# A change to a kernel

A Trainium2 kernel in raw Bass. Each change is traced through the code before it is run; then its result is given, and at the end why.

## The inputs

From the reference program:

~~~python
kernel_name = 'mk_recurrent_d1_jaxref_r8_4da4af'
~~~

The reference program's inputs, by name, type and shape:

~~~text
L0_attn_x: float32 [8, 512, 128]
L0_attn_Wkqv: float32 [4, 128, 384]
L0_attn_Wm1: float32 [4, 128, 256]
L0_attn_bm1: float32 [4, 256]
L0_attn_Wm2: float32 [4, 128, 128]
L0_attn_bm2: float32 [4, 128]
L0_attn_gn_g: float32 [4, 128]
L0_attn_gn_b: float32 [4, 128]
L0_attn_Wf1: float32 [4, 128, 256]
L0_attn_bf1: float32 [4, 256]
L0_attn_Wf2: float32 [4, 256, 128]
L0_attn_bf2: float32 [4, 128]
L0_attn_ln_g: float32 [4, 128]
L0_attn_ln_b: float32 [4, 128]
L0_ffn_gate_w: float32 [128, 8]
L0_ffn_w1: float32 [8, 128, 512]
L0_ffn_b1: float32 [8, 512]
L0_ffn_w2: float32 [8, 512, 128]
L0_ffn_b2: float32 [8, 128]
~~~

## The kernel

This version passes the check below. Parts that the changes do not touch are left out, as marked.

~~~python
import concourse.bass as bass
from concourse import mybir
from contextlib import ExitStack
def retention_moe_kernel(nc, x, Wkqv, Wm1, bm1, Wm2, bm2, gn_g, gn_b, Wf1, bf1, Wf2, bf2, ln_g, ln_b,
                         gate_w, w1, b1, w2, b2, row_floor, out):
    f32 = mybir.dt.float32
    f32r = mybir.dt.float32r
    i32 = mybir.dt.int32
    u32 = mybir.dt.uint32
    ALU = mybir.AluOpType
    ACT = mybir.ActivationFunctionType
    AX = mybir.AxisListType.X
    B, S, D = x.shape
    L = Wkqv.shape[0]
    E, FF = w1.shape[0], w1.shape[2]
    P = 128
    C = S // P
    KF = FF // P
    NT = B * C
# ... lines 20 to 32 left out
    with ctx:
        def sb(name, shape, dt=f32):
            return ctx.enter_context(nc.sbuf_tensor(name, shape, dt))
        def sem(name):
            return ctx.enter_context(nc.semaphore(name))
        pair = ctx.enter_context(nc.psum_tensor("pair", [P, 2, 512], f32))
        bank = {k: ctx.enter_context(nc.psum_tensor(f"bank{k}", [P, 512], f32)) for k in range(2, 8)}
        x_sb = sb("x_sb", [P, NT, D])
        xn = sb("xn", [P, NT, ROW])
        htok = sb("htok", [P, NT, H1])
        hT = sb("hT", [P, B, S])
        moe_w1 = sb("moe_w1", [P, E, FF + KF])
# ... lines 45 to 49 left out
        all_f1 = sb("all_f1", [P, L, 2 * D])
# ... lines 51 to 54 left out
        NPAR = 9
        GATE_B, VAL_B, W2_B, GN_G, GN_B, F_B, LN_G, LN_B = 0, 1, 2, 3, 4, 5, 7, 8
        all_par = sb("all_par", [P, L, NPAR])
        ident = sb("ident", [P, P])
        causal = sb("causal", [P, P])
        before = sb("before", [P, P])
# ... lines 61 to 65 left out
        q_sb = sb("q_sb", [P, S])
        A_sb = sb("A_sb", [P, C, P])
        S_sb = sb("S_sb", [P, C - 1, H1])
        u_sb = sb("u_sb", [P, C, D])
        uT_h = sb("uT_h", [P, S], f32r)
        uT_l = sb("uT_l", [P, S], f32r)
        y_h = sb("y_h", [P, S], f32r)
# ... lines 73 to 79 stand in the diff
        rs2 = sb("rs2", [P, C])
        rs3 = sb("rs3", [P, C])
        ln_st = sb("ln_st", [P, 2, C, 6])
        ln_mv = sb("ln_mv", [P, 2, C, 2])
        ln_ve = sb("ln_ve", [P, 2, C])
        ln_rs = sb("ln_rs", [P, 2, C])
        ln_nb = sb("ln_nb", [P, 2, C])
        x_st = sb("x_st", [P, NT, 6])
        x_mv = sb("x_mv", [P, NT, 2])
        x_ve = sb("x_ve", [P, NT])
        x_rs = sb("x_rs", [P, NT])
# ... lines 91 to 94 left out
        gn_m = sb("gn_m", [P, 2])
        gn_nv = sb("gn_nv", [P, 1])
        gn_ve = sb("gn_ve", [P, 1])
        gn_rs = sb("gn_rs", [P, 1])
        gn_sc = sb("gn_sc", [P, 1])
        gn_d = sb("gn_d", [P, 1])
        gn_bi = sb("gn_bi", [P, 1])
# ... lines 102 to 154 left out
        ln_shift = sem("ln_shift")
# ... lines 156 to 164 left out
        scattered = sem("scattered")
        pe_S, pe_q, pe_A, pe_u, pe_uT = sem("pe_S"), sem("pe_q"), sem("pe_A"), sem("pe_u"), sem("pe_uT")
        pe_g, pe_a, pe_w2, pe_gn, pe_f1 = sem("pe_g"), sem("pe_a"), sem("pe_w2"), sem("pe_gn"), sem("pe_f1")
        pe_z, pe_zT = sem("pe_z"), sem("pe_zT")
        S_part, S_done, q_done, A_done = sem("S_part"), sem("S_done"), sem("q_done"), sem("A_done")
        u_chain, u_done, uT_done = sem("u_chain"), sem("u_done"), sem("uT_done")
        gg_done, th_done, gt_done, act_done = sem("gg_done"), sem("th_done"), sem("gt_done"), sem("act_done")
        gs_chain, gs_done = sem("gs_chain"), sem("gs_done")
        gn_chain, gn_var, gn_rstd, gn_affine = sem("gn_chain"), sem("gn_var"), sem("gn_rstd"), sem("gn_affine")
        gn_done, y_done, G_done = sem("gn_done"), sem("y_done"), sem("G_done")
        z_half, part_made = sem("z_half"), sem("part_made")
        uT_split, y_high, y_split = sem("uT_split"), sem("y_high"), sem("y_split")
        z_done, hg_done, htok_done, hT_done = sem("z_done"), sem("hg_done"), sem("htok_done"), sem("hT_done")
# ... lines 178 to 181 left out
        pe_xt, xtT_done, pe_h, h_done = sem("pe_xt"), sem("xtT_done"), sem("pe_h"), sem("h_done")
# ... lines 183 to 185 left out
        e_s, e_last, dve_out = sem("e_s"), sem("e_last"), sem("dve_out")
        out_done = sem("out_done")
        block = ctx.enter_context(nc.Block())
        def need(eng, s, v):
            if not isinstance(v, int) or v > 0:
                eng.wait_ge(s, v)
# ... lines 192 to 197 left out
        def at(l, t, late, width, count):
            b, l = (t - late) % width, l + (t - late) // width
            if isinstance(l, int) and (l < 0 or l * width + b >= count):
                return None
            return l * width + b, b, l
        LB = L * B
# ... lines 204 to 207 left out
        EARLY, LATE = range(2)
        PLACES = [(s, place) for s in range(B - 1, LB) for place in (EARLY, LATE)
                  if not (place == EARLY and s in (B, B + 7, B + 14))][:TURNS]
        assert len(PLACES) == TURNS
        def turn(l, t, place):
            at_ = (l * B + t, place)
            return PLACES.index(at_) if at_ in PLACES else None
        def turns_before(l, t, place):
            return sum(p < (l * B + t, place) for p in PLACES)
# ... lines 217 to 236 stand in the diff
                sp.dma_start(x_sb[:, b * C:(b + 1) * C, :],
                             x[b].rearrange("(c p) d -> p c d", p=P)).then_inc(x_in[b], 16)
            load_x(0)
# ... lines 240 to 250 left out
            sp.dma_start(all_f1[:, :, :], Wf1.rearrange("l p f -> p l f")).then_inc(f1_in, 16)
# ... lines 252 to 260 left out
            sp.dma_start(slots[:, :, 0:H1],
                         fill.unsqueeze(1).broadcast_to([P, TILES, H1])).then_inc(filled_out, 16)
# ... lines 263 to 271 left out
            sp.wait_ge(scattered, 16 * NT)
# ... lines 273 to 293 left out
            for b in range(B):
                sp.dma_start(y_tok[:, b, :].rearrange("p (c d) -> p c d", c=C),
                             y_rows[b * S:(b + 1) * S, :].rearrange("(c p) d -> p c d", p=P)).then_inc(y_in[b], 16)
# ... lines 297 to 300 left out
            for i in range(2):
                sp.wait_ge(dve_out, B + i)
                half = slice(i * S // 2, (i + 1) * S // 2)
                sp.dma_start(out[LAST_B, half].rearrange("(c p) d -> p c d", p=P),
                             y_tok[:, LAST_B, half].rearrange("p (c d) -> p c d", c=C // 2)).then_inc(out_done, 16)
            sp.wait_ge(out_done, 16 * (B + 1))
        @block.gpsimd
        def _(pool):
# ... lines 309 to 323 left out
            pool.memset(htok[:, :, D:H1], 1.0).then_inc(col_made, 1)
# ... lines 325 to 332 left out
            def ln_pow(k, b):
                pool.wait_ge(ln_var, k + 1)
                pool.tensor_tensor(ln_rs[:, b % 2, :], ln_ve[:, b % 2, :], half_neg[:, :], ALU.pow)\
                    .then_inc(ln_rstd, 1)
# ... lines 337 to 343 left out
            def split(whole, high, low):
# ... lines 345 to 347 left out
                pool.tensor_tensor(low, whole, high, ALU.subtract).then_inc(part_made, 1)
# ... lines 349 to 352 left out
            def split_f1(l):
                split(all_f1[:, l, :], f1_parts[:, l, 0, :], f1_parts[:, l, 1, :])
# ... lines 355 to 358 left out
            assert sum(map(sum, SCATTERS.values())) == NT
            def scatter(l, t, place):
                if not (l == 0 and t in SCATTERS):
                    return
                start = sum(sum(SCATTERS[k]) for k in SCATTERS if k < t) + sum(SCATTERS[t][:place])
                if start == 0 and SCATTERS[t][place]:
                    pool.wait_ge(slots_found, 1)
                    pool.wait_ge(filled_out, 32)
                    pool.wait_ge(half_set, 1)
                for k in range(start, start + SCATTERS[t][place]):
                    pool.indirect_dma_start(x_slots[:, :], bass.IndirectOffsetOnAxis(ap=pos[:, k:k + 1], axis=0),
# ... lines 370 to 403 stand in the diff
                if j is None or j < TILE_LAG:
                    return
                i = j - TILE_LAG
                if i == 0:
                    pool.wait_ge(info_in, 16)
                pool.wait_ge(yt_done, i + 1)
                pool.tensor_scalar(yt[ring(i)][:, :], yt[ring(i)][:, :], slot_info[:, i, 1:2], None, ALU.mult)\
                    .then_inc(yt_weighed, 1)
                pool.wait_ge(yt_weighed, i + 1)
                pool.indirect_dma_start(y_rows[:, :],
                                        bass.IndirectOffsetOnAxis(ap=slot_info[:, i, 0:1].bitcast(i32), axis=0),
                                        yt[ring(i)][:, :], None).then_inc(yt_out[ring(i)], 16)
# ... lines 416 to 427 left out
        def _(act):
            act.dma_start(wkqv_sb, Wkqv.rearrange("l p f -> p l f")).then_inc(kqv_in, 16)
            for b in range(B + 1):
                if b < B:
                    act.wait_ge(x_shift, b + 1)
                    for c in range(C - 1):
                        k = b * C + c
                        last = act.activation(xn[:, k, 0:D], x_sb[:, k, :], ACT.Identity, bias=x_nb[:, k:k + 1],
                                              scale=x_rs[:, k:k + 1])
                    last.then_inc(xn_done, 1)
                if b:
                    act.wait_ge(pe_xT, b)
                    act.activation(hT[:, b - 1, :], pair[:, (b - 1) % 2, :], ACT.Copy).then_inc(xT_done, 1)
# ... lines 441 to 445 left out
            def tile_gelu(j):
                if j is not None and 1 <= j <= TILES:
                    i = j - 1
                    act.wait_ge(pe_h, i + 1)
                    need(act, pe_y, i)
                    for k in range(KF):
                        last = act.activation(h_T[:, k * P:(k + 1) * P], bank[5][:, k * P:(k + 1) * P], ACT.Gelu,
                                              bias=w1_t[ring(i)][:, FF + k:FF + k + 1])
                    last.then_inc(h_done, 1)
            def gate(l, t):
                if w := at(l, t, 1, B, LB):
                    n, b, li = w
                    if n == 0:
                        act.wait_ge(par_done, 1)
                    act.wait_ge(pe_g, n + 1)
                    act.activation(th_sb[:, :], bank[3][:, :], ACT.Tanh, bias=all_par[:, li, GATE_B:GATE_B + 1],
                                   scale=0.5).then_inc(th_done, 1)
                    act.activation(gg_sb[:, :], bank[3][:, :], ACT.Identity, bias=all_par[:, li, GATE_B:GATE_B + 1],
                                   scale=0.5).then_inc(gg_done, 1)
            def layernorm(l, t):
                if w := at(l, t, 3, B, LB):
                    n, b, _ = w
                    act.wait_ge(z_half, n + 1)
                    for c in range(C // 2, C):
                        last = act.activation(zhat[:, b % 2, c, :], bank[7][:, c * D:(c + 1) * D], ACT.Identity,
# ... lines 471 to 477 stand in the diff
                act.wait_ge(y_in[b], 16)
                act.activation(th_y[:, b * C:(b + 1) * C, 0:D], y_tok[:, b, :].rearrange("p (c d) -> p c d", c=C),
                               ACT.Tanh).then_inc(e_th, 1)
            def queries(l, t):
                if w := at(l, t, 0, B, LB):
                    act.wait_ge(pe_q, w[0] + 1)
# ... lines 484 to 535 stand in the diff
            loaded = {}
            def ln_stats(k, b):
                for c in range(C):
                    last = dve.bn_stats(ln_st[:, b % 2, c, :], bank[7][:, c * D:(c + 1) * D])
                last.then_inc(ln_chain, 1)
            def ln_moments(k, b):
                dve.wait_ge(ln_chain, 2 * k + 1)
                for c in range(C):
                    last = dve.bn_aggr(ln_mv[:, b % 2, c, :], ln_st[:, b % 2, c, :])
                last.then_inc(ln_chain, 1)
                dve.wait_ge(ln_chain, 2 * k + 2)
                dve.tensor_scalar(ln_ve[:, b % 2, :], ln_mv[:, b % 2, :, 1], EPS, None, ALU.add)\
                    .then_inc(ln_var, 1)
            def ln_shifts(k, b):
                dve.wait_ge(ln_rstd, k + 1)
                dve.scalar_tensor_tensor(ln_nb[:, b % 2, :], ln_mv[:, b % 2, :, 0], -1.0, ln_rs[:, b % 2, :],
                                         ALU.mult, ALU.mult).then_inc(ln_shift, 1)
# ... lines 553 to 564 left out
            for b in range(B + 1):
# ... lines 566 to 571 left out
                if b:
                    dve.wait_ge(x_rstd, b)
                    dve.scalar_tensor_tensor(x_nb[:, of_last], x_mv[:, of_last, 0], -1.0, x_rs[:, of_last],
                                             ALU.mult, ALU.mult).then_inc(x_shift, 1)
# ... lines 576 to 580 left out
                if b:
                    k = b * C - 1
                    dve.wait_ge(x_shift, b)
                    dve.tensor_scalar(xn[:, k, 0:D], x_sb[:, k, :], x_rs[:, k:k + 1], x_nb[:, k:k + 1],
                                      ALU.mult, ALU.add).then_inc(xn_last, 1)
                if b < B:
                    dve.wait_ge(x_chain, chained)
                    dve.tensor_scalar(x_ve[:, of_b], x_mv[:, of_b, 1], EPS, None, ALU.add).then_inc(x_var, 1)
# ... lines 589 to 599 left out
            dve.tensor_copy(all_par[:, :, LN_B], rowsT[:, R_LB:R_LB + L]).then_inc(par_done, 1)
# ... lines 601 to 615 left out
            def shift_logits():
# ... lines 617 to 620 left out
                dve.tensor_tensor(r_c[:, :, :], r_lg[:, :, :], over_e(r_mx[:, :]), ALU.subtract).then_inc(r_shift, 1)
# ... lines 622 to 627 left out
            def expert_weight():
# ... lines 629 to 631 left out
                dve.tensor_scalar(xn[:, :, H1 + 1], weight[:, :], 0.5, None, ALU.mult).then_inc(half_set, 1)
# ... lines 633 to 664 left out
            def silu_y(b):
                dve.wait_ge(e_th, b + 1)
                y = y_tok[:, b, :].rearrange("p (c d) -> p c d", c=C)
                dve.scalar_tensor_tensor(y, tokens(th_y, b), 1.0, y, ALU.add, ALU.mult).then_inc(e_silu, 1)
            def outputs(bs):
                for b in bs:
                    dve.wait_ge(e_silu, b + 1)
                    dve.wait_ge(htok_done, LB - B + b + 1)
                    y = y_tok[:, b, :].rearrange("p (c d) -> p c d", c=C)
                    dve.tensor_tensor(y, y, tokens(htok, b), ALU.mult).then_inc(e_s, 1)
                for b in bs:
                    dve.wait_ge(e_s, b + 1)
                    y = y_tok[:, b, :].rearrange("p (c d) -> p c d", c=C)
                    dve.tensor_tensor(y, y, tokens(x_sb, b), ALU.add).then_inc(dve_out, 1)
            def prepare_last():
# ... lines 680 to 683 left out
                dve.tensor_tensor(tokens(th_y, LAST_B), y, over_c(all_lg), ALU.mult).then_inc(e_last, 1)
                dve.wait_ge(e_last, 1)
                dve.tensor_tensor(y, y, over_c(all_lb), ALU.mult).then_inc(e_last, 1)
                dve.wait_ge(e_last, 2)
                dve.tensor_tensor(y, y, tokens(x_sb, LAST_B), ALU.add).then_inc(e_last, 1)
            def finish_last():
                for i in range(2):
                    half = slice(i * C // 2, (i + 1) * C // 2)
                    y = y_tok[:, LAST_B, :].rearrange("p (c d) -> p c d", c=C)[:, half, :]
                    g = tokens(th_y, LAST_B)[:, half, :]
                    dve.wait_ge((z_half, z_done)[i], LB)
                    dve.wait_ge(e_last, 3 + i)
                    dve.tensor_tensor(g, zhat[:, LAST_B % 2, half, :], g, ALU.mult).then_inc(e_last, 1)
                    dve.wait_ge(e_last, 4 + i)
                    dve.tensor_tensor(y, y, g, ALU.add).then_inc(dve_out, 1)
            def split_u(l, t):
                if w := at(l, t, 0, B, LB):
                    dve.wait_ge(uT_done, w[0] + 1)
                    dve.tensor_tensor(uT_l[:, :], bank[2][:, :], uT_h[:, :], ALU.subtract).then_inc(uT_split, 1)
            def gn_moments(l, t):
                if w := at(l, t, 1, B, LB):
                    n, b, _ = w
                    dve.wait_ge(pe_gn, n + 1)
                    dve.tensor_copy(gn_m[:, :], bank[3][:, 0:2]).then_inc(gn_chain, 1)
                    dve.wait_ge(gn_chain, n * 4 + 1)
                    dve.scalar_tensor_tensor(gn_nv[:, :], gn_m[:, 0:1], gn_m[:, 0:1], gn_m[:, 1:2],
                                             ALU.mult, ALU.subtract).then_inc(gn_chain, 1)
                    dve.wait_ge(gn_chain, n * 4 + 2)
# ... lines 712 to 718 stand in the diff
                    dve.tensor_copy(S_sb[:, 0, :], pair[:, 1, 0:H1]).then_inc(S_part, 1)
                    for c in range(1, C - 1):
# ... lines 721 to 748 stand in the diff
                    dve.wait_ge(pe_a, n + 1)
                    if n == 0:
# ... lines 751 to 756 stand in the diff
                if w := at(l, t, 0, B, LB):
                    n, b, _ = w
                    dve.wait_ge(pe_u, n + 1)
                    if isinstance(n, int) and n == 0:
# ... lines 761 to 765 left out
                    dve.scalar_tensor_tensor(two(rs2), row_sum, -1.0, two(rs1), ALU.mult, ALU.max)\
# ... lines 767 to 770 left out
                    dve.tensor_tensor(u_sb[:, :, :].rearrange("p (k c) d -> p k c d", k=2), u_pair[:, :, :, 0:D],
                                      rs3[:, :].rearrange("p (k c) -> p k c", k=2).unsqueeze(3)
                                      .broadcast_to([P, 2, C // 2, D]), ALU.mult).then_inc(u_done, 1)
                if w := at(l, t, 1, B, LB):
                    n, b, li = w
# ... lines 776 to 779 left out
                    dve.wait_ge(gs_chain, n * 3 + 2)
                    dve.tensor_tensor(gs[:, 0:1], gs_mv[:, 0:1], all_par[:, li, W2_B:W2_B + 1], ALU.add)\
                        .then_inc(gs_chain, 1)
# ... lines 783 to 790 stand in the diff
                    gelu_bias()
                    count_tokens()
                if first and t == 2:
                    find_slots()
# ... lines 795 to 844 stand in the diff
                    return
                i = j - TILE_LAG
                bias = moe_b2[:, bass.ds(loaded[place_], 1), :].rearrange("p a f -> p (a f)")
                need(dve, yt_out[ring(i)], 16 * rounds(i))
                dve.wait_ge(pe_y, i + 1)
                dve.tensor_tensor(yt[ring(i)][:, :], bank[5][:, 0:D], bias, ALU.add).then_inc(yt_done, 1)
            def tile_expert(l, t, place_):
                j = turn(l, t, place_)
                if j is not None and j >= TILE_LAG:
                    i = j - TILE_LAG
                    loaded[place_] = dve.value_load(tile_e[0:1, i:i + 1], min_val=0, max_val=E - 1)
            def tile_in(l, t, place_):
                j = turn(l, t, place_)
                if j is not None and j < TILES:
                    dve.wait_ge(pe_xt, j + 1)
                    need(dve, pe_h, j)
                    dve.tensor_copy(xtT[:, :], bank[4][:, 0:P]).then_inc(xtT_done, 1)
            steps(dve, step, L, B, LAG)
        @block.tensor
        def _(pe):
            mm = nc.tensor.matmul
# ... lines 866 to 872 left out
            def products(l):
# ... lines 874 to 877 left out
                mm(dst[:, D:3 * D], src[:, 2 * D:3 * D], wm1_sb[:, l, :], start=True, stop=True).then_inc(pe_prod, 1)
# ... lines 879 to 889 left out
            for b in range(B):
# ... lines 891 to 910 left out
                if b == B - 1:
                    pe.wait_ge(rows_in, 16 * 8)
                    pe.transpose(bank[6][:, 0:NROWS], rows[:, :], ident[0:NROWS, 0:NROWS]).then_inc(pe_rows, 1)
# ... lines 914 to 934 left out
            def tile_front(l, t, place, gelu_read):
# ... lines 936 to 938 left out
                if 1 <= j <= TILES:
                    i = j - 1
                    pe.wait_ge(w1_in[ring(i)], 16 * (rounds(i) + 1))
                    pe.wait_ge(xtT_done, i + 1)
# ... lines 943 to 947 left out
                if j < TILES:
                    pe.wait_ge(xt_in[ring(j)], 16 * (rounds(j) + 1))
                    need(pe, xtT_done, j)
                    pe.wait_ge(G_done, gelu_read)
                    pe.transpose(bank[4][:, 0:P], xt[ring(j)][:, :], ident[:, :]).then_inc(pe_xt, 1)
            def parts_product(dst, weights, cols, high, low, done):
                mm(dst[:, :], weights[:, 0, cols], high[:, :], start=True, stop=False)
                mm(dst[:, :], weights[:, 1, cols], high[:, :], start=False, stop=False)
                mm(dst[:, :], weights[:, 0, cols], low[:, :], start=False, stop=True).then_inc(done, 1)
# ... lines 957 to 980 stand in the diff
                    n, b, _ = w
                    pe.wait_ge(z_done, n + 1)
                    for c in range(C):
                        last = pe.transpose(bank[7][:, c * P:(c + 1) * P], zhat[:, b % 2, c, :], ident[:, :])
                    last.then_inc(pe_zT, 1)
            def u_by_feature(l, t):
                if w := at(l, t, 0, B, LB):
                    n, b, _ = w
                    pe.wait_ge(u_done, n + 1)
                    need(pe, act_done, n)
                    for c in range(C):
# ... lines 992 to 998 stand in the diff
                        pe.wait_ge(z_done, n)
                    if n == 0:
                        pe.wait_ge(fb_done, 1)
                        pe.wait_ge(f2_in, 16)
# ... lines 1003 to 1009 stand in the diff
            def means(l, t):
                if w := at(l, t, 1, B, LB):
                    n, b, _ = w
                    pe.wait_ge(gs_done, n + 1)
                    need(pe, G_done, 2 * n)
                    pe.wait_ge(gg_done, n + 1)
                    mm(bank[3][:, 0:2], mean_of[:, :], gs[:, :], start=True, stop=True).then_inc(pe_gn, 1)
            def step(l, t):
                first = l == 0
                start = first and t == 0
                tile_expert(l, t, EARLY)
                tile_expert(l, t, LATE)
                if w := at(l, t, 0, B, LB):
                    n, b, li = w
                    tok = (lambda c: xn[:, b * C + c, 0:H1]) if first else (lambda c: htok[:, b * C + c, :])
                    if not first:
                        pe.wait_ge(htok_done, n - B + 1)
                        pe.wait_ge(hT_done, n - B + 1)
                    need(pe, u_done, n)
                    for c in range(C - 1):
                        last = mm(pair[:, 1, c * H1:(c + 1) * H1], tok(c)[:, 0:D], tok(c), start=True, stop=True)
                    last.then_inc(pe_S, 1)
# ... lines 1032 to 1037 stand in the diff
                    if b == 0:
                        pe.wait_ge(part_made, parts_made("w", li))
                    need(pe, gn_chain, 4 * n - 3)
                    parts_product(bank[3], all_w[:, li], slice(D, 2 * D), uT_h, uT_l, pe_g)
                    parts_product(bank[2], all_w[:, li], slice(0, D), uT_h, uT_l, pe_a)
                n2 = l * B + t - 2
                tile_back(l, t, EARLY)
                if w := at(l, t, 0, B, LB):
                    n, b, _ = w
                    pe.wait_ge(q_done, n + 1)
                    for c in range(C):
                        at_c = slice(c * P, (c + 1) * P)
                        last = mm(pair[:, 0, at_c], hT[:, b, at_c], q_sb[:, at_c], start=True, stop=True)
                    last.then_inc(pe_A, 1)
                    if start:
                        logits(L + 1)
                if first and t == 1:
                    pe.wait_ge(r_shift, 2)
# ... lines 1056 to 1069 stand in the diff
                    pe.wait_ge(A_done, n + 1)
                    pe.wait_ge(S_done, n + 1)
                    for c in range(C):
                        dst = pair[:, c // 2, (c % 2) * H1:(c % 2 + 1) * H1]
                        last = mm(dst, A_sb[:, c, :], tok(c), start=True, stop=c == 0)
                        if c:
                            last = mm(dst, q_sb[:, c * P:(c + 1) * P], S_sb[:, c - 1, :], start=False, stop=True)
# ... lines 1077 to 1080 left out
                if w := at(l, t, 1, B, LB):
                    n, b, li = w
# ... lines 1083 to 1085 left out
                    need(pe, gn_done, n)
                    mm(bank[6][:, :], all_w2[:, li, :], gg_sb[:, :], start=True, stop=True).then_inc(pe_w2, 1)
                if first and t == 1:
                    pe.wait_ge(rows_done, 1)
                    pe.wait_ge(f1_in, 16)
                    for i in range(2 * L):
                        last = mm(bank[7][:, i:i + 1], all_f1[:, i // 2, i % 2 * D:(i % 2 + 1) * D],
                                  rowsT[:, R_BF2 + i // 2:R_BF2 + i // 2 + 1], start=True, stop=True)
                    pe.wait_ge(bias1_in, 16)
# ... lines 1095 to 1105 stand in the diff
            steps(pe, step, L, B, LAG)
_INS = ['L0_attn_x', 'L0_attn_Wkqv', 'L0_attn_Wm1', 'L0_attn_bm1', 'L0_attn_Wm2', 'L0_attn_bm2', 'L0_attn_gn_g',
        'L0_attn_gn_b', 'L0_attn_Wf1', 'L0_attn_bf1', 'L0_attn_Wf2', 'L0_attn_bf2', 'L0_attn_ln_g', 'L0_attn_ln_b',
        'L0_ffn_gate_w', 'L0_ffn_w1', 'L0_ffn_b1', 'L0_ffn_w2', 'L0_ffn_b2']
def kernel(**inputs):
# ... lines 1111 to 1120 left out
    B, S, D = inputs['L0_attn_x'].shape
# ... lines 1122 to 1128 left out
~~~

## The check

Each version is built for the chip and then run in the instruction-level simulator with its race detector on. The run must end, and the outputs must be finite and agree with the reference within bounds. A version can fail by a data race, a semaphore race, a deadlock, NaN or inf, wrong values, a read of memory that it has not written, or a refusal by the build. The simulator fills memory that was never written with NaN and refuses most reads of bytes that still belong to an earlier tile.

## Change 1, to the kernel above

~~~diff
--- before.py
+++ after.py
@@ -73,7 +73,7 @@
         y_l = sb("y_l", [P, S], f32r)
         gg_sb = sb("gg_sb", [P, S])
         th_sb = sb("th_sb", [P, S])
-        y_sb = sb("y_sb", [P, S])
+        y_sb = sb("y_sb", [P, 2, S])
         G_sb = sb("G_sb", [P, 2, S])
         zhat = sb("zhat", [P, 2, C, D])
         rs1 = sb("rs1", [P, C])
@@ -217,20 +217,18 @@
         def turned(count):
             return min(count, TILES)
         def parted(l, t):
-            return turn(l, t, EARLY) is not None and l > 0
+            return 0 < l < L
         def parted_steps(l, t):
             return sum(parted(k // B, k % B) for k in range(l * B + t + 1))
-        def halves(l, t):
-            return (0, 1) if parted(l, t) else (1, 0)
         def ring(i):
             return i % RING
         def rounds(i):
             return i // RING
         LAST_B = B - 1
         LAST_LAYER = LB - B
-        TANH_AT = {LB - 2: (0, 1, 2), LB - 1: (3, 4, 5), LB: (6, 7)}
-        SILU_AT = {LB - 2: (0, 1, 2), LB - 1: (3, 4, 5), LB: (6, 7)}
-        OUT_AT = {LB - 1: (0, 1, 2), LB: (3,), LB + 1: (4, 5)}
+        TANH_AT = {LB - 2: (0, 1), LB - 1: (2, 3), LB: (4, 5), LB + 1: (6, 7)}
+        SILU_AT = {LB - 2: (0, 1), LB - 1: (2, 3), LB: (4, 5), LB + 1: (6, 7)}
+        OUT_AT = {LB - 1: (0,), LB: (1, 2), LB + 1: (3, 4), LB + 2: (5,)}
         @block.sync
         def _(sp):
             def load_x(b):
@@ -370,34 +368,30 @@
                                             xn[:, k, :], None).then_inc(scattered, 16)
             def step(l, t):
                 first = l == 0
+                scatter(l, t, 0)
+                if w := at(l, t, 3, B, LB):
+                    ln_pow(w[0], w[1])
+                tile_rows(l, t, EARLY)
+                scatter(l, t, 1)
                 w = at(l, t, 3, B, LB)
                 if w and w[0] != LB - 1:
                     n, b, li = w
-                    if n < LAST_LAYER:
-                        pool.wait_ge(pe_zT, n + 1)
-                    else:
-                        pool.wait_ge(z_done, n + 1)
-                    pool.tensor_tensor(zhat[:, b % 2, :, :], zhat[:, b % 2, :, :],
+                    rows_b = htok[:, b * C:(b + 1) * C, 0:D]
+                    pool.wait_ge(z_done, n + 1)
+                    pool.tensor_tensor(rows_b, zhat[:, b % 2, :, :],
                                        all_lg[:, li, :].unsqueeze(1).broadcast_to([P, C, D]), ALU.mult)\
                         .then_inc(hg_done, 1)
                     pool.wait_ge(hg_done, n + 1)
-                    pool.tensor_tensor(htok[:, b * C:(b + 1) * C, 0:D], zhat[:, b % 2, :, :],
+                    pool.tensor_tensor(rows_b, rows_b,
                                        all_lb[:, li, :].unsqueeze(1).broadcast_to([P, C, D]), ALU.add)\
                         .then_inc(htok_done, 1)
-                tile_rows(l, t, EARLY)
-                scatter(l, t, 0)
                 if first and t == B - 1:
-                    for k in range(1, L - 1):
+                    for k in range(1, L):
                         split_f1(k)
                 tile_rows(l, t, LATE)
                 if w := at(l, t, 1, B, LB):
                     pool.wait_ge(gn_var, w[0] + 1)
                     pool.tensor_tensor(gn_rs[:, :], gn_ve[:, :], half_neg[:, 0:1], ALU.pow).then_inc(gn_rstd, 1)
-                scatter(l, t, 1)
-                if w := at(l, t, 2, B, LB):
-                    ln_pow(w[0], w[1])
-                if first and t == B - 1:
-                    split_f1(L - 1)
                 scatter(l, t, 2)
             def tile_rows(l, t, place):
                 j = turn(l, t, place)
@@ -471,7 +465,7 @@
                                               bias=ln_nb[:, b % 2, c:c + 1], scale=ln_rs[:, b % 2, c:c + 1])
                     last.then_inc(z_done, 1)
             def late_turn_before(l, t):
-                if turn(l, t, EARLY) is not None or l * B + t == 0:
+                if l * B + t == 0:
                     return None
                 return turn(l, t - 1, LATE) if t else turn(l - 1, B - 1, LATE)
             def tanh_y(b):
@@ -484,52 +478,44 @@
                     act.activation(q_sb[:, :], pair[:, 0, :], ACT.Copy).then_inc(q_done, 1)
             def step(l, t):
                 first = l == 0
-                ends = l == L
-                if not first or t < 2:
-                    queries(l, t)
+                tile_gelu(late_turn_before(l, t))
+                if w := at(l, t, 2, B, LB):
+                    n = w[0]
+                    act.wait_ge(gn_affine, n + 1)
+                    act.activation(y_sb[:, n % 2, :], bank[6][:, :], ACT.Identity, bias=gn_bi[:, :],
+                                   scale=gn_sc[:, :]).then_inc(gn_done, 1)
+                queries(l, t)
                 if parted(l, t):
-                    w = at(l, t, 2, B, LB)
-                    act.wait_ge(y_done, w[0] + 1)
-                    act.activation(y_h[:, :], y_sb[:, :], ACT.Copy).then_inc(y_high, 1)
-                if not parted(l, t):
-                    gate(l, t)
-                layernorm(l, t)
-                tile_gelu(late_turn_before(l, t))
-                if parted(l, t):
-                    gate(l, t)
+                    n = l * B + t - 2
+                    act.wait_ge(y_done, n + 1)
+                    act.activation(y_h[:, :], y_sb[:, n % 2, :], ACT.Copy).then_inc(y_high, 1)
+                gate(l, t)
                 if first and t == 1:
                     act.wait_ge(r_shift, 1)
                     act.activation(r_a[:, :, :], r_c[:, :, :], ACT.Exp).then_inc(r_exp, 1)
+                layernorm(l, t)
                 tile_gelu(turn(l, t, EARLY))
                 if w := at(l, t, 2, B, LB):
                     if w[0] == 0:
                         act.wait_ge(fb_done, 1)
-                    for i, k in enumerate(halves(l, t)):
-                        act.wait_ge(pe_f1, w[0] * 2 + i + 1)
+                    for k in range(2):
+                        act.wait_ge(pe_f1, w[0] * 2 + k + 1)
                         act.activation(G_sb[:, k, :], bank[3 + k][:, :], ACT.Gelu,
                                        bias=all_par[:, w[2], F_B + k:F_B + k + 1]).then_inc(G_done, 1)
+                if l * B + t in TANH_AT:
+                    if l * B + t == LB - 2:
+                        act.wait_ge(scattered, 16 * NT)
+                    for b in TANH_AT[l * B + t]:
+                        tanh_y(b)
                 w = at(l, t, 3, B, LB)
                 if w and w[0] < LAST_LAYER:
                     n, b, li = w
                     act.wait_ge(pe_zT, n + 1)
                     act.activation(hT[:, b, :], bank[7][:, :], ACT.Identity, bias=all_par[:, li, LN_B:LN_B + 1],
                                    scale=all_par[:, li, LN_G:LN_G + 1]).then_inc(hT_done, 1)
-                if l * B + t in TANH_AT:
-                    if l * B + t == LB - 2:
-                        act.wait_ge(scattered, 16 * NT)
-                    for b in TANH_AT[l * B + t]:
-                        tanh_y(b)
                 if w := at(l, t, 0, B, LB):
                     act.wait_ge(pe_uT, w[0] + 1)
                     act.activation(uT_h[:, :], bank[2][:, :], ACT.Copy).then_inc(uT_done, 1)
-                if first and 1 <= t < B - 1:
-                    queries(l, t + 1)
-                if w := at(l, t, 1, B, LB):
-                    act.wait_ge(gn_affine, w[0] + 1)
-                    act.activation(y_sb[:, :], bank[6][:, :], ACT.Identity, bias=gn_bi[:, :],
-                                   scale=gn_sc[:, :]).then_inc(gn_done, 1)
-                if turn(l + (t + 1) // B, (t + 1) % B, EARLY) is not None:
-                    tile_gelu(turn(l, t, LATE))
             steps(act, step, L, B, LAG)
         @block.vector
         def _(dve):
@@ -712,7 +698,17 @@
                     dve.tensor_scalar(gn_ve[:, :], gn_nv[:, :], -1.0, EPS, ALU.mult, ALU.add).then_inc(gn_var, 1)
             def step(l, t):
                 first = l == 0
-                ends = l == L
+                s = l * B + t
+                if w := at(l, t, 2, B, LB):
+                    n, b, li = w
+                    dve.wait_ge(gn_rstd, n + 1)
+                    dve.tensor_tensor(gn_sc[:, :], gn_rs[:, :], all_par[:, li, GN_G:GN_G + 1], ALU.mult)\
+                        .then_inc(gn_chain, 1)
+                    dve.tensor_tensor(gn_d[:, :], all_par[:, li, W2_B:W2_B + 1], gn_m[:, 0:1], ALU.subtract)\
+                        .then_inc(gn_chain, 1)
+                    dve.wait_ge(gn_chain, n * 4 + 4)
+                    dve.scalar_tensor_tensor(gn_bi[:, :], gn_d[:, :], gn_sc[:, :], all_par[:, li, GN_B:GN_B + 1],
+                                             ALU.mult, ALU.add).then_inc(gn_affine, 1)
                 if w := at(l, t, 0, B, LB):
                     n, b, _ = w
                     dve.wait_ge(pe_S, n + 1)
@@ -721,28 +717,29 @@
                         dve.wait_ge(S_part, n * (C - 2) + c)
                         dve.tensor_tensor(S_sb[:, c, :], pair[:, 1, c * H1:(c + 1) * H1], S_sb[:, c - 1, :], ALU.add)\
                             .then_inc(S_part if c < C - 2 else S_done, 1)
-                tile_out(l, t, EARLY)
-                if parted(l, t):
-                    dve.wait_ge(y_high, parted_steps(l, t))
-                    dve.tensor_tensor(y_l[:, :], y_sb[:, :], y_h[:, :], ALU.subtract).then_inc(y_split, 1)
+                if w := at(l, t, 2, B, LB):
+                    n, b, _ = w
+                    dve.wait_ge(gn_done, n + 1)
+                    dve.tensor_tensor(y_sb[:, n % 2, :], y_sb[:, n % 2, :], hT[:, b, :], ALU.add).then_inc(y_done, 1)
                 if first and t == 1:
                     choose_expert()
                 if first and t == 2:
                     count_tiles()
-                if w := at(l, t, 0, B, LB):
-                    n, b, _ = w
-                    dve.wait_ge(pe_A, n + 1)
-                    dve.tensor_tensor(A_sb[:, :, :], pair[:, 0, :].rearrange("p (c i) -> p c i", c=C),
-                                      causal[:, :].unsqueeze(1).broadcast_to([P, C, P]), ALU.mult)\
-                        .then_inc(A_done, 1)
+                if parted(l, t):
+                    n = s - 2
+                    dve.wait_ge(y_high, parted_steps(l, t))
+                    dve.tensor_tensor(y_l[:, :], y_sb[:, n % 2, :], y_h[:, :], ALU.subtract).then_inc(y_split, 1)
+                if w := at(l, t, 3, B, LB):
+                    dve.wait_ge(pe_z, w[0] + 1)
+                    ln_stats(w[0], w[1])
+                    ln_moments(w[0], w[1])
+                tile_out(l, t, EARLY)
                 if w := at(l, t, 1, B, LB):
                     n, b, _ = w
                     dve.wait_ge(gg_done, n + 1)
                     dve.wait_ge(th_done, n + 1)
                     dve.scalar_tensor_tensor(gg_sb[:, :], th_sb[:, :], 1.0, gg_sb[:, :], ALU.add, ALU.mult)\
                         .then_inc(gt_done, 1)
-                if not first:
-                    tile_in(l, t, EARLY)
                 if w := at(l, t, 1, B, LB):
                     n, b, li = w
                     dve.wait_ge(gt_done, n + 1)
@@ -751,6 +748,24 @@
                         dve.wait_ge(par_done, 1)
                     dve.scalar_tensor_tensor(gg_sb[:, :], bank[2][:, :], all_par[:, li, VAL_B:VAL_B + 1], gg_sb[:, :],
                                              ALU.add, ALU.mult).then_inc(act_done, 1)
+                if w := at(l, t, 0, B, LB):
+                    n, b, _ = w
+                    dve.wait_ge(pe_A, n + 1)
+                    dve.tensor_tensor(A_sb[:, :, :], pair[:, 0, :].rearrange("p (c i) -> p c i", c=C),
+                                      causal[:, :].unsqueeze(1).broadcast_to([P, C, P]), ALU.mult)\
+                        .then_inc(A_done, 1)
+                tile_in(l, t, EARLY)
+                if w := at(l, t, 3, B, LB):
+                    n, b, _ = w
+                    ln_shifts(n, b)
+                    need(dve, htok_done, n - 1)
+                    dve.wait_ge(ln_shift, n + 1)
+                    for c in range(C // 2):
+                        last = dve.tensor_scalar(zhat[:, b % 2, c, :], bank[7][:, c * D:(c + 1) * D],
+                                                 ln_rs[:, b % 2, c:c + 1], ln_nb[:, b % 2, c:c + 1], ALU.mult, ALU.add)
+                    last.then_inc(z_half, 1)
+                if s == LB + 2:
+                    finish_last()
                 if first and t == 1:
                     expert_weight()
                 tile_expert(l, t, LATE)
@@ -783,8 +798,6 @@
                     dve.wait_ge(gs_chain, n * 3 + 3)
                     dve.scalar_tensor_tensor(gs[:, 1:2], gs[:, 0:1], gs[:, 0:1], gs_mv[:, 1:2], ALU.mult, ALU.add)\
                         .then_inc(gs_done, 1)
-                if first:
-                    tile_in(l, t, EARLY)
                 if first and t == 0:
                     shift_logits()
                 if first and t == 1:
@@ -795,50 +808,15 @@
                 if first and t == 3:
                     find_experts()
                 tile_out(l, t, LATE)
-                for stage in (gn_moments, split_u) if first and 2 <= t < B - 1 else (split_u, gn_moments):
-                    stage(l, t)
-                if l * B + t in (LB - 1, LB + 1):
-                    outputs(OUT_AT[l * B + t])
-                if l * B + t == LB + 1:
+                gn_moments(l, t)
+                split_u(l, t)
+                for b in SILU_AT.get(s, ()):
+                    silu_y(b)
+                outputs(OUT_AT.get(s, ()))
+                if s == LB + 1:
                     prepare_last()
-                if w := at(l, t, 2, B, LB):
-                    dve.wait_ge(pe_z, w[0] + 1)
-                    ln_stats(w[0], w[1])
-                if w := at(l, t, 1, B, LB):
-                    n, b, li = w
-                    dve.wait_ge(gn_rstd, n + 1)
-                    dve.tensor_tensor(gn_sc[:, :], gn_rs[:, :], all_par[:, li, GN_G:GN_G + 1], ALU.mult)\
-                        .then_inc(gn_chain, 1)
-                    dve.tensor_tensor(gn_d[:, :], all_par[:, li, W2_B:W2_B + 1], gn_m[:, 0:1], ALU.subtract)\
-                        .then_inc(gn_chain, 1)
-                    dve.wait_ge(gn_chain, n * 4 + 4)
-                    dve.scalar_tensor_tensor(gn_bi[:, :], gn_d[:, :], gn_sc[:, :], all_par[:, li, GN_B:GN_B + 1],
-                                             ALU.mult, ALU.add).then_inc(gn_affine, 1)
-                if w := at(l, t, 2, B, LB):
-                    ln_moments(w[0], w[1])
-                if l * B + t == LB + 1:
-                    outputs((LAST_B - 1,))
                 tile_in(l, t, LATE)
-                if w := at(l, t, 1, B, LB):
-                    n, b, _ = w
-                    dve.wait_ge(gn_done, n + 1)
-                    dve.tensor_tensor(y_sb[:, :], y_sb[:, :], hT[:, b, :], ALU.add).then_inc(y_done, 1)
                 tile_expert(l + (t + 1) // B, (t + 1) % B, EARLY)
-                if w := at(l, t, 2, B, LB):
-                    n, b, _ = w
-                    ln_shifts(n, b)
-                    need(dve, htok_done, n - 1)
-                    dve.wait_ge(ln_shift, n + 1)
-                    for c in range(C // 2):
-                        last = dve.tensor_scalar(zhat[:, b % 2, c, :], bank[7][:, c * D:(c + 1) * D],
-                                                 ln_rs[:, b % 2, c:c + 1], ln_nb[:, b % 2, c:c + 1], ALU.mult, ALU.add)
-                    last.then_inc(z_half, 1)
-                for b in SILU_AT.get(l * B + t, ()):
-                    silu_y(b)
-                if l * B + t == LB:
-                    outputs(OUT_AT[LB])
-                if l * B + t == LB + 1:
-                    finish_last()
             def tile_out(l, t, place_):
                 j = turn(l, t, place_)
                 if j is None or j < TILE_LAG:
@@ -957,24 +935,23 @@
             def gelu_first(l, t, i):
                 if w := at(l, t, 2, B, LB):
                     n, b, li = w
-                    k = halves(l, t)[i]
+                    k = i
                     if parted(l, t):
-                        if b in (0, 7):
+                        if b == 0 or l * B + t == B:
                             pe.wait_ge(part_made, parts_made("f1", li))
                         pe.wait_ge(y_split, parted_steps(l, t))
                     else:
                         pe.wait_ge(y_done, n + 1)
                     need(pe, G_done, 2 * n)
                     if k == 0:
-                        need(pe, gg_done, n + 2 if not (isinstance(n, int) and n + 2 > LB) else LB)
+                        need(pe, gg_done, min(n + 2, LB))
                     else:
-                        if l:
-                            need(pe, xtT_done, turned(turns_before(l, t, LATE)))
+                        need(pe, xtT_done, turned(turns_before(l, t, LATE)))
                     cols = slice(k * D, (k + 1) * D)
                     if parted(l, t):
                         parts_product(bank[3 + k], f1_parts[:, li], cols, y_h, y_l, pe_f1)
                     else:
-                        mm(bank[3 + k][:, :], all_f1[:, li, cols], y_sb[:, :], start=True, stop=True).then_inc(pe_f1, 1)
+                        mm(bank[3 + k][:, :], all_f1[:, li, cols], y_sb[:, n % 2, :], start=True, stop=True).then_inc(pe_f1, 1)
             def zhat_by_feature(l, t):
                 w = at(l, t, 3, B, LB)
                 if w and w[0] < LAST_LAYER:
@@ -992,7 +969,7 @@
                         last = pe.transpose(bank[2][:, c * P:(c + 1) * P], u_sb[:, c, :], ident[:, :])
                     last.then_inc(pe_uT, 1)
             def gelu_second(l, t):
-                if w := at(l, t, 2, B, LB):
+                if w := at(l, t, 3, B, LB):
                     n, b, li = w
                     need(pe, hT_done, min(n, LAST_LAYER))
                     if n > LAST_LAYER:
@@ -1003,7 +980,7 @@
                     pe.wait_ge(G_done, 2 * n + 2)
                     for c in range(C):
                         at_c = slice(c * P, (c + 1) * P)
-                        mm(bank[7][:, at_c], y_sb[:, at_c], ident[:, :], start=True, stop=False, is_transpose=True)
+                        mm(bank[7][:, at_c], y_sb[:, n % 2, at_c], ident[:, :], start=True, stop=False, is_transpose=True)
                         for k in range(2):
                             last = mm(bank[7][:, at_c], G_sb[:, k, at_c], all_f2[:, li, k, :], start=False, stop=k == 1)
                     last.then_inc(pe_z, 1)
@@ -1032,6 +1009,7 @@
                     mm(pair[:, 0, :], next_m[:, li, :], hT[:, b, :], start=True, stop=True).then_inc(pe_q, 1)
                     if start:
                         logits(L)
+                gelu_second(l, t)
                 if w := at(l, t, 1, B, LB):
                     n, b, li = w
                     pe.wait_ge(uT_split, n + 1)
@@ -1056,14 +1034,9 @@
                     oh = r_oh[:, :, :].rearrange("p t e -> p (t e)")
                     mm(bank[5][:, 0:TE], before[:, :], oh, start=True, stop=True)
                     mm(bank[5][:, TE:2 * TE], ones[:, 0:P], oh, start=True, stop=True).then_inc(pe_prefix, 1)
-                if not first:
-                    tile_front(l, t, EARLY, n2 * 2)
-                if parted(l, t):
-                    zhat_by_feature(l, t)
+                tile_front(l, t, EARLY, n2 * 2)
                 gelu_first(l, t, 0)
                 gelu_first(l, t, 1)
-                if not parted(l, t):
-                    zhat_by_feature(l, t)
                 if w := at(l, t, 0, B, LB):
                     n, b, _ = w
                     tok = (lambda c: xn[:, b * C + c, 0:H1]) if first else (lambda c: htok[:, b * C + c, :])
@@ -1095,11 +1068,9 @@
                     pe.transpose(bank[7][:, 2 * L:2 * L + E * KF], b1_rows[:, :], ident[0:E * KF, 0:E * KF])\
                         .then_inc(pe_fb, 1)
                 tile_back(l, t, LATE)
-                if first:
-                    tile_front(l, t, EARLY, n2 * 2 + 2)
-                for stage in ((gelu_second, means, u_by_feature) if first and 2 <= t < B - 1 else
-                              (means, gelu_second) if l == L else (u_by_feature, gelu_second, means)):
-                    stage(l, t)
+                zhat_by_feature(l, t)
+                u_by_feature(l, t)
+                means(l, t)
                 tile_front(l, t, LATE, n2 * 2 + 2)
                 if l == 0 and t == B - 2:
                     pe.wait_ge(route_done, 1)
~~~

### Trace

1. Hunks, in order.
- `y_sb` becomes `[P, 2, S]`, 2 KiB more per partition at S = 512.
- `parted` becomes `0 < l < L`, and `halves` goes. `TANH_AT`, `SILU_AT` and `OUT_AT` are redrawn.
- Pool: scatters move up, `ln_pow` moves to stage 3, and the layer-norm scale is written into `htok` instead of `zhat`. The `pe_zT` wait goes.
- ACT: `late_turn_before` is widened, the bank 6 read moves to stage 2, and the look-ahead `queries` goes.
- DVE: the group-norm affine and `y_done` move to stage 2. Layer-norm statistics move to stage 3. `A_done` follows `act_done`. `tile_in` EARLY, the silu/output calls and `finish_last` move.
- PE: `gelu_second` moves to stage 3, early in the step; `tile_front` EARLY, `zhat_by_feature` and `means` have new places.

2. `y_sb` parity. At step s, ACT writes slot (s-2)%2 while `gelu_second` reads slot (s-3)%2, which differ. Slot reuse comes at s+1, when ACT writes n = s-1. That write waits `gn_affine`, which descends from `pe_gn` of `means` at step s. `means` follows `gelu_second` in PE order, and the Trainium skill (TensorE page) states that matmuls complete in program order. This closes at s = 3, at a middle step, and at s = LB+1, whose `pe_gn` is raised at step LB.

3. Does anything read `y_h` or `G_sb` too late? ACT waits both `pe_f1` counts in step s-1 before rewriting `y_h` in step s. `G_sb` is rewritten only after `pe_f1` of step s, and that matmul stands after `gelu_second` on PE. Both are ordered.

4. Parted steps. The first is s = B, with n = B-2 and li = 0. The test `b == 0 or l * B + t == B` waits for `parts_made("f1", 0)` there. For l ≥ 1, t = 2 gives b = 0 and waits for the new li. The two f1 splitting calls on Pool merge in the same order, so the `part_made` sequence is kept. The body of `parts_made` is left out.

5. Bank 7. `gelu_second` for n = s-3 waits `hT_done` ≥ min(n, LAST_LAYER), so the previous transpose has been read. For n > LAST_LAYER it waits `z_done` ≥ n; `z_done` follows `z_half` through `act.wait_ge(z_half, n + 1)`. At n = 0 it waits `fb_done`. No overlap remains here.

6. Bank 3. The gate product at step s needs `gn_chain` 4n-3, so `gn_m` of n-1 has been read. `gelu_first` k=0 needs `gg_done` min(n+2, LB), which is s in mid-run. `means` needs `G_done` 2n with n = s-1, so both halves of n = s-2 have been read. Bank 4 at EARLY needs `G_done` 2(s-2), supplied in step s-1; its next writer waits `xtT_done` for all turns before LATE.

7. Is there a cycle in a middle step? The chains are:
- DVE affine → ACT `gn_done` → DVE `y_done` → ACT `y_high` → DVE `y_split`.
- PE `pe_z` → DVE `ln_var` → Pool `ln_pow` → DVE `z_half` → ACT `z_done` → PE transposes.

Before `z_half`, DVE needs `pe_A` and `pe_xt`, and PE issues both ahead of its `z_done` wait. No cycle shows in these lines.

8. Removed Pool wait `pe_zT`. Pool no longer overwrites `zhat`, so nothing needs it. The new write goes to `htok[b]`, whose matmul readers ran three steps earlier and lie before `pe_z` on PE. The in-place add waits `hg_done`. DVE's rewrite of `zhat` needs `htok_done` ≥ n-1, which covers Pool's read of n-2, the same parity.

9. Scatters at t = B-1: PE now waits for `xt_in` before `gelu_first`, and SP waits `scattered` ≥ 16·NT. Could place 2 at that step hang? The `SCATTERS` values are left out. In the earlier order, Pool places 1 and 2 already lay behind `gn_var`, which came after PE's EARLY transpose, so the passing table could use only place 0 there. Place 0 now stands first.

10. Epilogue table. The old outputs were (0,1,2), (3,), (4,5), plus the explicit `outputs((LAST_B - 1,))`, so tokens 0 to 6 were each output once. `finish_last` handled token 7. The old tables name tokens 0..7, so B = 8 and LAST_B = 7.

11. The new table is LB-1: (0,), LB: (1,2), LB+1: (3,4), LB+2: (5,). The line `outputs((LAST_B - 1,))` is deleted, and the only call left is `outputs(OUT_AT.get(s, ()))`. Does another line output token 6? `silu_y(6)` runs at LB+1 but raises only `e_silu`. `prepare_last` works on LAST_B and raises `e_last` in its printed lines. `finish_last` adds two halves of token 7. Nothing replaces the deleted call.

12. Count `dve_out`. `outputs` adds one per token: six, for tokens 0 to 5. `finish_last` adds two. The total is 8, where the old code gave 7 + 2 = 9. SP executes `sp.wait_ge(dve_out, B + i)` for i = 0 and 1, so it needs 8 and then 9. The ninth increment never comes. SP stops there, and `sp.wait_ge(out_done, 16 * (B + 1))` is never reached.

13. Order inside LB+2. `finish_last()` stands before the `outputs` call, so the sixth and seventh increments come from token 7 and the eighth from token 5. If the left-out SP lines 297 to 300 wait `b + 1` for each token, SP would store token 5 while DVE still rewrites it, which is a data race. Those lines are not printed, so this is likely but not shown.

14. `e_s` waits: token 5 waits `e_s` ≥ 6, and tokens 0 to 4 gave 5 before it, so DVE itself finishes. `e_last` runs 3, 4, 5 as needed.

15. Weighing. The pipeline reorder appears ordered in the printed lines. The lost output of token 6 leaves `dve_out` at 8 against a wait of 9 on every schedule. The possible race on token 5 ranks second because its DMA loop is hidden. The forecast is a hang of the SP queue at the last store.

Verdict before the run: it deadlocks (chance of passing: 4 in 100).

### Result

The version failed with a data race.

~~~text
RaceCondition: Single-core race (core 0)
WRITE(moe_w1) without proper synchronization with prior op READ(moe_w1) that updates out_done to 96, but this WRITE only waited on out_done >= 0. The prior op is SDMA packets on HWDGE queue of SP (qSPDynamicHW) engines 0,1,2,3,4,5,6,7,8,9,10,11,12,13,14,15 (#122 on engine 0).
Prior Instruction I-851 :  SP DMACopy wait:S[dve_out]>=6 out=[dt.float32@out_set+327680:[[128, 128], [16384, 4], [1, 128]]] in=[dt.float32@moe_w1_set+2560:[[4128, 128], [128, 4], [1, 128]]] queue=qSPDynamicHW mode=Copy oob_is_err=True cce_op=AluOpType.bypass single_packet=False ant_dge_precooked=True  update:S[out_done]+=16
Current Instruction I-5587 : DVE TensorTensor wait:S[htok_done]>=30 out=[dt.float32@moe_w1_set+2560:[[4128, 128], [1, 512]]] in=[dt.float32@moe_w1_set+2560:[[4128, 128], [1, 512]], dt.float32@htok_set+2580:[[4128, 128], [129, 4], [1, 128]]] op=AluOpType.mult  update:S[e_s]++1
~~~

## Trying a fix

Step 13: SP's `dve_out>=6` store reads token 5 at offset 2560 = 5 · 512. `finish_last()` supplied counts 6 and 7 before I-5587, token 5's multiply, which waited `htok_done>=30`. The patch restores token order and token 6, missing by steps 11 and 12.

~~~diff
--- before.py
+++ after.py
@@ -229,5 +229,5 @@
         TANH_AT = {LB - 2: (0, 1), LB - 1: (2, 3), LB: (4, 5), LB + 1: (6, 7)}
         SILU_AT = {LB - 2: (0, 1), LB - 1: (2, 3), LB: (4, 5), LB + 1: (6, 7)}
-        OUT_AT = {LB - 1: (0,), LB: (1, 2), LB + 1: (3, 4), LB + 2: (5,)}
+        OUT_AT = {LB - 1: (0,), LB: (1, 2), LB + 1: (3, 4), LB + 2: (5, 6)}
         @block.sync
         def _(sp):
@@ -765,6 +765,4 @@
                                                  ln_rs[:, b % 2, c:c + 1], ln_nb[:, b % 2, c:c + 1], ALU.mult, ALU.add)
                     last.then_inc(z_half, 1)
-                if s == LB + 2:
-                    finish_last()
                 if first and t == 1:
                     expert_weight()
@@ -814,4 +812,6 @@
                     silu_y(b)
                 outputs(OUT_AT.get(s, ()))
+                if s == LB + 2:
+                    finish_last()
                 if s == LB + 1:
                     prepare_last()
~~~

Tokens 0 to 6 now raise `dve_out` to 7 in order, and the halves of token 7 raise it to 8 and 9, as SP's printed waits need. Token 6 has `e_silu` 7 from step LB+1 and `htok_done` LB-1 from Pool at that step. No space or semaphore is added. DVE had already passed `finish_last` in the failing run, so few hidden faults remain; wrong values are the chief risk. Chance of passing: 88 in 100.

The patched version passed the check.

The run confirms that token order and the nine increments pass the check; the patched version was not run on a chip. The patch cures the race and the missing output of token 6. It gives up the early place of `finish_last()`, which now stands behind the outputs of tokens 5 and 6. No run tested the table hunk or the move alone. The waits of the stores of tokens 0 to 6 stand in left-out lines, and the message prints only that of token 5, `dve_out>=6`, so for the other six the match of count and token is inferred.

## Why change 1 failed

The rule, from the message and the code, is that a store's wait must not be met until an increment ordered after the last write of the bytes that the store reads has arrived. Here the count of 6 was met by the first half of token 7, ahead of token 5's writes. Before the change, every `outputs` call stood ahead of `finish_last()`, which kept that order. A chip would be harmed: the Trainium skill (Architecture page) states that the engines run in parallel and synchronize only through semaphores, so the store could take token 5 without its product and sum.

The trace in hindsight. Step 15 ranked the faults wrongly. Step 13 described the reported race correctly but called it only likely, and step 15 set it below the hang because the SP loop is left out. The printed code already pointed to its waits: `sp.wait_ge(dve_out, B + i)` takes counts 8 and 9 for token 7, and `16 * (B + 1)` asks for nine stores, which leaves counts 1 to 7 as the likely waits for tokens 0 to 6. Step 15 also overlooked order in time: the DVE write at LB+2 comes while the program still runs, before any stall on the ninth increment could be reported.

Step 6 misnames what its first wait shows: the count 4n-3 of `gn_chain` is raised by the copy that reads bank 3 into `gn_m`, so it shows that bank 3 has been read, not `gn_m`. This does not touch the outcome.

Steps 11 and 12 hold on the printed lines. The hang would follow, but no run showed it, because the race stopped the simulator first. The patched version has neither fault, since it gives 7 + 2 = 9 in token order.

To carry over. When stores are released by a running count on one semaphore, list each increment in issue order beside the store it releases whenever calls that raise it are moved or deleted. A wrong order can release a store before its bytes are written, even where the total is right, and a total that is too small leaves the last wait unmet.
